# Pacing of the embedding-row gathers on the GpSimd queue, from tile 1 on

A Trainium2 kernel in raw Bass, reviewed for correctness before it was run.

## The reference

~~~python
import numpy as np
import jax
import jax.numpy as jnp
def _softmax(x, axis=-1):
    return jax.nn.softmax(x, axis=axis)
def _gelu(x):
    return jax.nn.gelu(x, approximate=True)
def _silu(x):
    return jax.nn.silu(x)
def _sigmoid(x):
    return jax.nn.sigmoid(x)
def _layernorm(x, axis=-1, eps=1e-05):
    m = jnp.mean(x, axis=axis, keepdims=True)
    v = jnp.var(x, axis=axis, keepdims=True)
    return (x - m) / jnp.sqrt(v + eps)
def _scatter_add(tgt, idx, src, axis=0):
    return tgt.at[idx].add(src)
def _segment_sum(src, seg, n):
    return jax.ops.segment_sum(src, seg, n)
kernel_name = 'mk_dlrm_tower_d1_rec_r8_aae74c'
def setup_inputs(seed: int=0):
    np.random.seed(seed)
    _w = jnp.asarray
    def _rec_inputs():
        import jax
        import jax.numpy as jnp
        _tk = jax.random.key(seed)
        dense_ctx = jax.random.normal(jax.random.fold_in(_tk, 190), (512, 16), jnp.float32)
        ids = jnp.stack([jax.random.randint(jax.random.fold_in(_tk, 200 + f), (512,), 0, v, jnp.int32) for f, v in enumerate([12500, 12500, 1000, 125000, 12500, 125000, 1000, 1000, 12500, 1000, 1250, 12500, 125000, 125000, 1250, 125000, 1000, 12500, 1250, 125000, 12500, 1250, 125000, 1250, 1250, 1250])], axis=1)
        tbl_0 = 0.05 * jax.random.normal(jax.random.fold_in(_tk, 500 + 0), (12500, 32), jnp.float32)
        tbl_1 = 0.05 * jax.random.normal(jax.random.fold_in(_tk, 500 + 1), (12500, 32), jnp.float32)
        tbl_2 = 0.05 * jax.random.normal(jax.random.fold_in(_tk, 500 + 2), (1000, 32), jnp.float32)
        tbl_3 = 0.05 * jax.random.normal(jax.random.fold_in(_tk, 500 + 3), (125000, 32), jnp.float32)
        tbl_4 = 0.05 * jax.random.normal(jax.random.fold_in(_tk, 500 + 4), (12500, 32), jnp.float32)
        tbl_5 = 0.05 * jax.random.normal(jax.random.fold_in(_tk, 500 + 5), (125000, 32), jnp.float32)
        tbl_6 = 0.05 * jax.random.normal(jax.random.fold_in(_tk, 500 + 6), (1000, 32), jnp.float32)
        tbl_7 = 0.05 * jax.random.normal(jax.random.fold_in(_tk, 500 + 7), (1000, 32), jnp.float32)
        tbl_8 = 0.05 * jax.random.normal(jax.random.fold_in(_tk, 500 + 8), (12500, 32), jnp.float32)
        tbl_9 = 0.05 * jax.random.normal(jax.random.fold_in(_tk, 500 + 9), (1000, 32), jnp.float32)
        tbl_10 = 0.05 * jax.random.normal(jax.random.fold_in(_tk, 500 + 10), (1250, 32), jnp.float32)
        tbl_11 = 0.05 * jax.random.normal(jax.random.fold_in(_tk, 500 + 11), (12500, 32), jnp.float32)
        tbl_12 = 0.05 * jax.random.normal(jax.random.fold_in(_tk, 500 + 12), (125000, 32), jnp.float32)
        tbl_13 = 0.05 * jax.random.normal(jax.random.fold_in(_tk, 500 + 13), (125000, 32), jnp.float32)
        tbl_14 = 0.05 * jax.random.normal(jax.random.fold_in(_tk, 500 + 14), (1250, 32), jnp.float32)
        tbl_15 = 0.05 * jax.random.normal(jax.random.fold_in(_tk, 500 + 15), (125000, 32), jnp.float32)
        tbl_16 = 0.05 * jax.random.normal(jax.random.fold_in(_tk, 500 + 16), (1000, 32), jnp.float32)
        tbl_17 = 0.05 * jax.random.normal(jax.random.fold_in(_tk, 500 + 17), (12500, 32), jnp.float32)
        tbl_18 = 0.05 * jax.random.normal(jax.random.fold_in(_tk, 500 + 18), (1250, 32), jnp.float32)
        tbl_19 = 0.05 * jax.random.normal(jax.random.fold_in(_tk, 500 + 19), (125000, 32), jnp.float32)
        tbl_20 = 0.05 * jax.random.normal(jax.random.fold_in(_tk, 500 + 20), (12500, 32), jnp.float32)
        tbl_21 = 0.05 * jax.random.normal(jax.random.fold_in(_tk, 500 + 21), (1250, 32), jnp.float32)
        tbl_22 = 0.05 * jax.random.normal(jax.random.fold_in(_tk, 500 + 22), (125000, 32), jnp.float32)
        tbl_23 = 0.05 * jax.random.normal(jax.random.fold_in(_tk, 500 + 23), (1250, 32), jnp.float32)
        tbl_24 = 0.05 * jax.random.normal(jax.random.fold_in(_tk, 500 + 24), (1250, 32), jnp.float32)
        tbl_25 = 0.05 * jax.random.normal(jax.random.fold_in(_tk, 500 + 25), (1250, 32), jnp.float32)
        _rk = jax.random.fold_in(_tk, 7)
        W_top1 = 0.0606339 * jax.random.normal(jax.random.fold_in(_tk, 801), (272, 512), jnp.float32)
        W_top2 = 0.0441942 * jax.random.normal(jax.random.fold_in(_tk, 802), (512, 256), jnp.float32)
        W_top3 = 0.0625 * jax.random.normal(jax.random.fold_in(_tk, 803), (256, 1), jnp.float32)
        b_top1 = jnp.zeros((512,), jnp.float32)
        b_top2 = jnp.zeros((256,), jnp.float32)
        return (dense_ctx, ids, tbl_0, tbl_1, tbl_2, tbl_3, tbl_4, tbl_5, tbl_6, tbl_7, tbl_8, tbl_9, tbl_10, tbl_11, tbl_12, tbl_13, tbl_14, tbl_15, tbl_16, tbl_17, tbl_18, tbl_19, tbl_20, tbl_21, tbl_22, tbl_23, tbl_24, tbl_25, W_top1, b_top1, W_top2, b_top2, W_top3)
    dense_ctx, ids, tbl_0, tbl_1, tbl_2, tbl_3, tbl_4, tbl_5, tbl_6, tbl_7, tbl_8, tbl_9, tbl_10, tbl_11, tbl_12, tbl_13, tbl_14, tbl_15, tbl_16, tbl_17, tbl_18, tbl_19, tbl_20, tbl_21, tbl_22, tbl_23, tbl_24, tbl_25, W_top1, b_top1, W_top2, b_top2, W_top3 = _rec_inputs()
    def _L0_rec_setup():
        import jax, jax.numpy as jnp
        import numpy as np
        M_FIELDS = 26
        H1 = 128
        H2 = 128
        BATCH = 256
        EMB_K = 32
        def _cin_layer(x_prev, x0, W, b):
            return jnp.einsum('bik,bjk,hij->bhk', x_prev, x0, W) + b[None, :, None]
        key = jax.random.key(seed)
        k0, k1, k2, k3, k4 = jax.random.split(key, 5)
        inputs = jax.random.normal(k0, (BATCH, M_FIELDS, EMB_K), dtype=jnp.float32)
        W1 = jax.random.normal(k1, (H1, M_FIELDS, M_FIELDS), dtype=jnp.float32) * 0.05
        b1 = jax.random.normal(k2, (H1,), dtype=jnp.float32) * 0.05
        W2 = jax.random.normal(k3, (H2, H1, M_FIELDS), dtype=jnp.float32) * 0.05
        b2 = jax.random.normal(k4, (H2,), dtype=jnp.float32) * 0.05
        return {'inputs': inputs, 'W1': W1, 'b1': b1, 'W2': W2, 'b2': b2}
    _L0_rec_all = _L0_rec_setup()
    _L0_rec_in = {k: v for k, v in _L0_rec_all.items() if k in ('W1', 'b1', 'W2', 'b2')}
    del _L0_rec_all
    return {'dense_ctx': dense_ctx, 'ids': ids, 'tbl_0': tbl_0, 'tbl_1': tbl_1, 'tbl_2': tbl_2, 'tbl_3': tbl_3, 'tbl_4': tbl_4, 'tbl_5': tbl_5, 'tbl_6': tbl_6, 'tbl_7': tbl_7, 'tbl_8': tbl_8, 'tbl_9': tbl_9, 'tbl_10': tbl_10, 'tbl_11': tbl_11, 'tbl_12': tbl_12, 'tbl_13': tbl_13, 'tbl_14': tbl_14, 'tbl_15': tbl_15, 'tbl_16': tbl_16, 'tbl_17': tbl_17, 'tbl_18': tbl_18, 'tbl_19': tbl_19, 'tbl_20': tbl_20, 'tbl_21': tbl_21, 'tbl_22': tbl_22, 'tbl_23': tbl_23, 'tbl_24': tbl_24, 'tbl_25': tbl_25, 'W_top1': W_top1, 'b_top1': b_top1, 'W_top2': W_top2, 'b_top2': b_top2, 'W_top3': W_top3, 'L0_rec_W1': _L0_rec_in['W1'], 'L0_rec_b1': _L0_rec_in['b1'], 'L0_rec_W2': _L0_rec_in['W2'], 'L0_rec_b2': _L0_rec_in['b2']}
def reference(dense_ctx, ids, tbl_0, tbl_1, tbl_2, tbl_3, tbl_4, tbl_5, tbl_6, tbl_7, tbl_8, tbl_9, tbl_10, tbl_11, tbl_12, tbl_13, tbl_14, tbl_15, tbl_16, tbl_17, tbl_18, tbl_19, tbl_20, tbl_21, tbl_22, tbl_23, tbl_24, tbl_25, W_top1, b_top1, W_top2, b_top2, W_top3, L0_rec_W1, L0_rec_b1, L0_rec_W2, L0_rec_b2):
    import jax
    import jax.numpy as jnp
    def _L0_rec_ref(inputs, W1, b1, W2, b2):
        import jax, jax.numpy as jnp
        import numpy as np
        M_FIELDS = 26
        H1 = 128
        H2 = 128
        BATCH = 256
        EMB_K = 32
        def _cin_layer(x_prev, x0, W, b):
            return jnp.einsum('bik,bjk,hij->bhk', x_prev, x0, W) + b[None, :, None]
        x1 = _cin_layer(inputs, inputs, W1, b1)
        x2 = _cin_layer(x1, inputs, W2, b2)
        res = jnp.concatenate([x1, x2], axis=1)
        return jnp.sum(res, axis=-1)
    e = jnp.stack([tbl_0[ids[:, 0]], tbl_1[ids[:, 1]], tbl_2[ids[:, 2]], tbl_3[ids[:, 3]], tbl_4[ids[:, 4]], tbl_5[ids[:, 5]], tbl_6[ids[:, 6]], tbl_7[ids[:, 7]], tbl_8[ids[:, 8]], tbl_9[ids[:, 9]], tbl_10[ids[:, 10]], tbl_11[ids[:, 11]], tbl_12[ids[:, 12]], tbl_13[ids[:, 13]], tbl_14[ids[:, 14]], tbl_15[ids[:, 15]], tbl_16[ids[:, 16]], tbl_17[ids[:, 17]], tbl_18[ids[:, 18]], tbl_19[ids[:, 19]], tbl_20[ids[:, 20]], tbl_21[ids[:, 21]], tbl_22[ids[:, 22]], tbl_23[ids[:, 23]], tbl_24[ids[:, 24]], tbl_25[ids[:, 25]]], axis=1)
    z = _L0_rec_ref(e, L0_rec_W1, L0_rec_b1, L0_rec_W2, L0_rec_b2)
    z = z.reshape(z.shape[0], -1)
    h = jnp.concatenate([z, dense_ctx], axis=1)
    h = jnp.maximum(h @ W_top1 + b_top1, 0.0)
    h = jnp.maximum(h @ W_top2 + b_top2, 0.0)
    y = h @ W_top3
    return y
_drawn_inputs = setup_inputs
def setup_inputs(seed=0):
    import zlib
    import numpy as np
    out = dict(_drawn_inputs(seed))
    spreads = {'b_top1': (0.0, 2.0), 'b_top2': (0.0, 0.8)}
    factors = {'tbl_0': 8.0,
     'tbl_1': 8.0,
     'tbl_2': 8.0,
     'tbl_3': 8.0,
     'tbl_4': 8.0,
     'tbl_5': 8.0,
     'tbl_6': 8.0,
     'tbl_7': 8.0,
     'tbl_8': 8.0,
     'tbl_9': 8.0,
     'tbl_10': 8.0,
     'tbl_11': 8.0,
     'tbl_12': 8.0,
     'tbl_13': 8.0,
     'tbl_14': 8.0,
     'tbl_15': 8.0,
     'tbl_16': 8.0,
     'tbl_17': 8.0,
     'tbl_18': 8.0,
     'tbl_19': 8.0,
     'tbl_20': 8.0,
     'tbl_21': 7.922,
     'tbl_22': 8.0,
     'tbl_23': 8.0,
     'tbl_24': 8.0,
     'tbl_25': 8.0,
     'L0_rec_W1': 8.0,
     'L0_rec_W2': 4.005,
     'dense_ctx': 5.365}
    for name, (base, spread) in spreads.items():
        noise = np.random.default_rng([zlib.crc32(name.encode()), seed]).standard_normal(out[name].shape)
        drawn = base * np.exp(spread * noise) if base else spread * noise
        out[name] = jnp.asarray(drawn.astype(out[name].dtype))
    for name, factor in factors.items():
        out[name] = (out[name] * factor).astype(out[name].dtype)
    return out
~~~

## The kernel before

This version passed the check below.

Parts that the change does not touch are left out, as marked.

~~~python
from contextlib import ExitStack
import numpy as np
import concourse.bass as bass
from concourse import mybir
F32 = mybir.dt.float32
I32 = mybir.dt.int32
ALU = mybir.AluOpType
ACT = mybir.ActivationFunctionType
P = 128
EMB = 32
FIELDS = 26
NB, NA = 8, 10
A0 = 2 * NB
SHIFTS = NA // 2
WRAP = SHIFTS - 1
PB = [sum(2 * (NB - e) for e in range(d)) for d in range(NB + 1)]
PA = PB[NB]
PHALF = PA + SHIFTS * NA
PONE = PHALF + NA // 2
PBC = PONE + 1
PAIRS = PBC + NB * NB
assert PONE == P - 1 and A0 + NA == FIELDS
ONE = FIELDS
JW = FIELDS + 1
J1 = NA + 1
H = 128
BATCH = 512
TILES = BATCH // P
QUADS = 4
GROUPS = P // QUADS
GSTEP = 8
STEPS = GROUPS // GSTEP
GBANK = 4
NBANK = GBANK * QUADS
NSTEP = GSTEP * QUADS
GPROD = 4
PRODS = GROUPS // GPROD
COL_B = PAIRS
COL_A = COL_B + A0
PCOLS = COL_A + NA + WRAP
M1 = PAIRS - P + A0
X_A = PAIRS
X_CB = X_A + A0 * NA
X_AB = X_CB + NB * NB
X_AC = X_AB + NA * NB
X_BC = X_AC + NA * NB
WCOLS = X_BC + NB * NB
CROSS_A = A0 * NA
CROSS_B = NB * NB + 2 * NA * NB
GRAM = NA // 2
GSLOTS = 3
BANDS = [(64, 0, 3, 0), (96, 3, 3, 0), (0, 6, 2, 1), (32, 8, 2, 1)]
K1 = 96 + A0
ORDER = [2, 6, 7, 9, 16, 10, 14, 0, 1, 3, 4, 5, 8, 11, 12, 13, 18, 23, 15, 17, 19, 20, 21, 22, 24, 25]
PARTS = [(0, A0, COL_B), (A0, 23, COL_A), (23, FIELDS, COL_A + 23 - A0)]
PACE = [0, 0, 0, 0, 0, 1, 1, 2, 3, 4, 5, 6, 7, 8, 9, 9, 10, 12, 13, 14, 16, 17]
PAUSES = [(0, 9), (0, 12), (0, 15), (1, 21), (2, 25)]
SMALL = [0, 1, 2, 3, 4, 5, 6, 16, 17]
CHUNKS = [8, 8, 8, 8, 8, 10, 10, 10, 10]
MAXC = max(CHUNKS)
SPLACE = [EMB * sum(CHUNKS[:e]) for e in range(len(SMALL) + 1)]
PICKS = [(0, 2), (2, 4), (4, 5), (5, 6), (6, 7), (7, 8), (8, 9)]
SHALF = 5
CROWS = P
CBITS = 7
PICKED = [7, 7, 7, 7]
FIRST = [sum(PICKED[:t]) for t in range(TILES + 1)]
NEEDS = [[sum(SMALL[e0] < PARTS[part][1] for e0, _ in PICKS[:n]) for part in range(3)] for n in PICKED]
def gathered(t, part):
    return [f for f in range(*PARTS[part][0:2]) if f not in SMALL[:PICKS[PICKED[t] - 1][1]]]
LOOKED = {1: [(), (), (0, 1), (2, 3), (4, 5, 6)], 2: [(0,), (1, 2), (3, 4), (5, 6), ()]}
WARM = 22
D_CTX = 16
N_TOP1 = 512
N_TOP2 = 256
MT1 = N_TOP1 // P
MT2 = N_TOP2 // P
RING = [3, 4, 5, 0, 1, 2]
W2PARTS = [(0, 8), (8, 16), (16, 26)]
SETUP = [("fold", j, 4) for j in range(0, A0, 4)] + [("fold", j, 2) for j in range(A0, FIELDS, 2)]
SETUP += [("ctB", x, 2) for x in range(0, A0, 2)]
SETUP += [("ctA", x, min(3, NA - x)) for x in range(0, NA, 3)]
SETUP += [("v0", j, min(4, FIELDS - j)) for j in range(A0, FIELDS, 4)]
SETUP += [("v1", x, min(4, NA - x)) for x in range(0, NA, 4)]
SETUP += [("v0", j, 4) for j in range(0, A0, 4)]
DONE = {kind: q + 1 for q, (kind, first, n) in enumerate(SETUP)}
FOLDS = DONE["fold"]
CROSSES = DONE["ctA"]
HIGH = CROSSES + 3
J2 = list(range(A0, FIELDS)) + list(range(A0))
HOME = [RING[q % len(RING)] for q in range(CROSSES)] + [0, 1, 2] + [3, 4, 0] + [3, 4, 0, 2]
FREE = [max([p + 1 for p in range(q) if HOME[p] == HOME[q]], default=0) for q in range(len(SETUP))]
BEHIND = {1: 0, 2: 1, 3: 2, 4: 3, 5: 4, 6: 5, 7: 6}
def dlrm_tower(nc, io, tables, out):
    with ExitStack() as ctx:
        def sb(name, shape, dt=F32):
            return ctx.enter_context(nc.sbuf_tensor(name, shape, dt))
        def sem(name):
            return ctx.enter_context(nc.semaphore(name))
        w1p = sb("w1p", [P, 2, WCOLS])
        w1t = sb("w1t", [P, 2, 1 + GSLOTS, H])
        w2t = sb("w2t", [P, FIELDS, H])
        wt1 = sb("wt1", [P, 2, N_TOP1])
        wt1c = sb("wt1c", [D_CTX, N_TOP1])
        wt2 = sb("wt2", [P, MT1, N_TOP2])
        vec = sb("vec", [P, 9])
        dctx = sb("dctx", [D_CTX, BATCH])
        ident = sb("ident", [P, P])
        quad = sb("quad", [P, QUADS])
        b2x32 = sb("b2x32", [P, 1])
        w1s = sb("w1s", [P, WCOLS])
        z1w = sb("z1w", [P, 1 + GSLOTS, H])
        ct_a = sb("ct_a", [P, NA, CROSS_A])
        ct_b = sb("ct_b", [P, A0, CROSS_B])
        fold_b = sb("fold_b", [P, A0, P])
        fold_a = sb("fold_a", [P, NA, PAIRS])
        v0 = sb("v0", [P, FIELDS, H])
        v1 = sb("v1", [P, GRAM, H])
        idx = sb("idx", [P, TILES, FIELDS], I32)
        idb = sb("idb", [P, 2, len(SMALL) * P], I32)
        onehot = idb[:].bitcast(F32)
        place_of = sb("place_of", [P, 1], I32)
        placef_of = sb("placef_of", [P, 1])
        chunk_no = sb("chunk_no", [P, MAXC], I32)
        chunkf = sb("chunkf", [P, MAXC])
        small = sb("small", [P, SPLACE[-1]])
        part_of = sb("part_of", [P, TILES, FIELDS], I32)
        partf = sb("partf", [P, TILES, FIELDS])
        chosen = sb("chosen", [P, TILES, len(SMALL), MAXC])
        picked = w1p[:, 0, 0:512]
        rows = [sb(f"rows{t}", [P, FIELDS, EMB]) for t in range(TILES)]
        prod = sb("prod", [P, GROUPS, PCOLS])
        diag = sb("diag", [P, GROUPS, QUADS, JW])
        t0 = sb("t0", [P, JW, P])
        t1 = sb("t1", [P, GRAM + GSLOTS, P])
        z = [sb(f"z{i}", [P, P]) for i in range(2)]
        h1 = sb("h1", [P, MT1, P])
        ones = h1[:, 0, :]
        h2 = sb("h2", [P, MT2, P])
        y = sb("y", [1, BATCH])
        bank = [ctx.enter_context(nc.psum_tensor(f"bank{i}", [P, 512], F32)) for i in range(8)]
        Z1, Z2 = bank[2], bank[1]
        L1 = [bank[3], bank[4], bank[5], bank[0]]
        L2, L3 = bank[1:3], bank[5]
        factors = [bank[6][:].rearrange("p (g f) -> p g f", f=A0),
                   bank[7][:, 0:GROUPS * NA].rearrange("p (g f) -> p g f", f=NA)]
        def slot_of(j):
            return (j + NB) % A0
        def home(q):
            return bank[HOME[q]]
        def arrive(pick):
            return bank[7 - pick % 2]
        s_idx = sem("s_idx")
        s_got = [[sem(f"s_got{t}_{part}") for part in range(3)] for t in range(TILES)]
        s_w1p, s_w1t, s_vec, s_wt = (sem(n) for n in ("s_w1p", "s_w1t", "s_vec", "s_wt"))
        s_idb = [sem(f"s_idb{t}") for t in range(TILES)]
        s_small = [sem(f"s_small{i}") for i in range(2)]
        s_w2 = [sem(f"s_w2{i}") for i in range(len(W2PARTS))]
        s_iota = sem("s_iota")
        s_oh = sem("s_oh")
        s_ch = sem("s_ch")
        s_em = sem("s_em")
        s_pick = sem("s_pick")
        s_sum = sem("s_sum")
        s_diag = sem("s_diag")
        s_late = sem("s_late")
        s_ident = sem("s_ident")
        s_w1s = sem("s_w1s")
        s_z1w = sem("s_z1w")
        s_pad = sem("s_pad")
        s_dv = sem("s_dv")
        s_cross = sem("s_cross")
        s_su = sem("s_su")
        s_sf = sem("s_sf")
        s_turn = [sem(f"s_turn{i}") for i in range(3)]
        s_dup = sem("s_dup")
        s_fac = [sem(f"s_fac{i}") for i in range(3)]
        s_pa = sem("s_pa")
        s_pb = sem("s_pb")
        s_m0 = sem("s_m0")
        s_m1 = sem("s_m1")
        s_e0 = sem("s_e0")
        s_e1 = sem("s_e1")
        s_eg = sem("s_eg")
        s_z1 = sem("s_z1")
        s_z2 = sem("s_z2")
        s_z1s = sem("s_z1s")
        s_z2s = sem("s_z2s")
        s_l1 = sem("s_l1")
        s_h1 = sem("s_h1")
        s_l2 = sem("s_l2")
        s_h2 = sem("s_h2")
        s_l3 = sem("s_l3")
        s_y = sem("s_y")
        s_out = sem("s_out")
        def bands(s):
            m1 = bank[3 * (s % 2) + 2]
            n = slice(s * NSTEP, (s + 1) * NSTEP)
            return [(t1[p0:p0 + A0, GRAM + slot:GRAM + slot + nb, n],
                     m1[64:64 + A0, 0:NSTEP * J1].rearrange("p (n j) -> p j n", n=NSTEP)[:, b:b + nb])
                    for p0, b, nb, slot in BANDS]
        block = ctx.enter_context(nc.Block())
        @block.sync
        def _(sp):
            sp.dma_start(idx[:], io["ids"]).then_inc(s_idx, 16)
            sp.dma_start(idb[:, 0, :], on_all(io["idt"], 0)).then_inc(s_idb[0], 16)
            sp.dma_start(small[:, 0:SPLACE[SHALF]], io["small"][:, 0:SPLACE[SHALF]]).then_inc(s_small[0], 16)
            sp.dma_start(small[:, SPLACE[SHALF]:], io["small"][:, SPLACE[SHALF]:]).then_inc(s_small[1], 16)
            (j0, j1), got = W2PARTS[-1], s_w2[-1]
            sp.dma_start(w2t[:, j0:j1, :], io["w2t"][:, j0:j1, :]).then_inc(got, 16)
            sp.dma_start(idb[:, 1, :], on_all(io["idt"], 1)).then_inc(s_idb[1], 16)
            sp.wait_ge(s_m0, 1)
            sp.dma_start(w1t[:], io["w1t"]).then_inc(s_w1t, 16)
            sp.wait_ge(s_m0, 2)
            sp.dma_start(wt1[:], io["W_top1"][0:2 * H, :].rearrange("(c p) n -> p c n", p=P)).then_inc(s_wt, 16)
            sp.dma_start(wt1c[:], io["W_top1"][2 * H:2 * H + D_CTX, :]).then_inc(s_wt, 16)
            sp.wait_ge(s_m0, 3)
            sp.dma_start(wt2[:], io["W_top2"].rearrange("(c p) n -> p c n", p=P)).then_inc(s_wt, 16)
            for t in range(2, TILES):
                sp.wait_ge(s_em, FIRST[t - 1])
                sp.dma_start(idb[:, t % 2, :], on_all(io["idt"], t)).then_inc(s_idb[t], 16)
            sp.wait_ge(s_y, TILES)
            sp.dma_start(out.rearrange("(o b) c -> o (b c)", o=1), y[:]).then_inc(s_out, 16)
            sp.wait_ge(s_out, 16)
        @block.gpsimd
        def _(pool):
            nc.gpsimd.memset(ones, 1.0).then_inc(s_ident, 1)
            pool.wait_ge(s_ident, 1)
            nc.gpsimd.affine_select(out=ident[:], in_=ones, compare_op=ALU.is_equal, fill=0.0, base=0,
                                    pattern=[[-1, P]], channel_multiplier=1).then_inc(s_ident, 1)
            nc.gpsimd.iota(place_of[:], pattern=[[0, 1]], base=0, channel_multiplier=1).then_inc(s_iota, 1)
            nc.gpsimd.iota(chunk_no[:], pattern=[[1, MAXC]], base=0, channel_multiplier=0).then_inc(s_iota, 1)
            pool.wait_ge(s_idx, 16)
            issued = 0
            for t in range(TILES):
                for part in range(len(PARTS)):
                    for n, f in enumerate(gathered(t, part)):
                        if issued < len(PACE) and PACE[issued]:
                            pool.wait_ge(s_sf, PACE[issued])
                        issued += 1
                        pool.indirect_dma_start(
                            rows[t][:, f, :], None, tables[f],
                            bass.IndirectOffsetOnAxis(ap=idx[:, t, f:f + 1], axis=0)).then_inc(s_got[t][part], 16)
                        if issued >= len(PACE) and (part, f) in PAUSES:
                            for p in range(part):
                                pool.wait_ge(s_got[t][p], 16 * len(gathered(t, p)))
                            pool.wait_ge(s_got[t][part], 16 * (n + 1))
        @block.tensor
        def _(pe):
            pe.wait_ge(s_ident, 2)
            for _ in range(WARM):
                nc.tensor.matmul(bank[7][:, 0:P], ident[:], ident[:], start=True, stop=True)
            def look_up(t, pick):
                e0, e1 = PICKS[pick]
                ps = arrive(pick)
                if pick == 0:
                    pe.wait_ge(s_oh, t + 1)
                if t == 0 and e0 in (0, SHALF):
                    pe.wait_ge(s_small[e0 // SHALF], 16)
                if t and pick == 0:
                    pe.wait_ge(s_pb, t * PRODS)
                if t or pick >= 2:
                    pe.wait_ge(s_pick, FIRST[t] + pick - 1)
                for e in range(e0, e1):
                    c = slice(SPLACE[e] - SPLACE[e0], SPLACE[e + 1] - SPLACE[e0])
                    mm = nc.tensor.matmul(ps[:, c], onehot[:, t % 2, e * P:(e + 1) * P],
                                          small[:, SPLACE[e]:SPLACE[e + 1]], start=True, stop=True)
                mm.then_inc(s_em, 1)
            def make(q):
                kind, x0, n = SETUP[q]
                ps = home(q)
                if FREE[q]:
                    pe.wait_ge(s_sf, FREE[q])
                if kind == "fold":
                    if x0 == 0:
                        pe.wait_ge(s_w1s, 1)
                    for i, (j0, j1) in enumerate(W2PARTS):
                        if x0 == j0:
                            pe.wait_ge(s_w2[i], 16)
                    width = P if x0 < A0 else PAIRS
                    for i in range(n):
                        mm = nc.tensor.matmul(ps[:, i * width:(i + 1) * width], w2t[:, x0 + i, :], w1s[:, 0:width],
                                              start=True, stop=True)
                elif kind == "ctB":
                    c0 = X_CB if x0 < NB else X_AB
                    for i in range(n):
                        mm = nc.tensor.matmul(ps[:, i * CROSS_B:(i + 1) * CROSS_B], w2t[:, x0 + i, :],
                                              w1s[:, c0:c0 + CROSS_B], start=True, stop=True)
                elif kind == "ctA":
                    for i in range(n):
                        mm = nc.tensor.matmul(ps[:, i * CROSS_A:(i + 1) * CROSS_A], w2t[:, A0 + x0 + i, :],
                                              w1s[:, X_A:X_A + CROSS_A], start=True, stop=True)
                elif kind == "v0":
                    if x0 in (0, A0):
                        pe.wait_ge(s_cross, 1 if x0 else 2)
                    for i in range(n):
                        j = x0 + i
                        weights = fold_a[:, j - A0, 0:P] if j >= A0 else fold_b[:, slot_of(j), :]
                        mm = nc.tensor.transpose(ps[:, i * H:(i + 1) * H], weights, ident[:])
                elif kind == "v1":
                    for i in range(n):
                        mm = nc.tensor.transpose(ps[0:64, i * H:(i + 1) * H], fold_a[:, x0 + i, P:PAIRS], ident[:])
                mm.then_inc(s_su, 1)
            def step(t, s):
                b0 = 3 * (s % 2)
                if s == 0:
                    pe.wait_ge(s_pa, 2 * t + 1)
                    if t == 0:
                        pe.wait_ge(s_late, 1)
                        pe.wait_ge(s_sf, CROSSES - 4)
                    pe.wait_ge(s_diag, (t + 1) * len(PARTS) - 1)
                if s == STEPS // 2:
                    pe.wait_ge(s_pa, 2 * t + 2)
                if t == 0 and s == 1:
                    pe.wait_ge(s_sf, CROSSES)
                if s >= 2:
                    pe.wait_ge(s_e0, t * STEPS + s - 1)
                for g in range(GSTEP):
                    G = s * GSTEP + g
                    if G % GPROD == 0:
                        pe.wait_ge(s_pb, t * PRODS + G // GPROD + 1)
                    if t and s == 0 and g == GBANK:
                        pe.wait_ge(s_h2, t * MT2)
                    m0 = bank[b0 + g // GBANK][:].rearrange("p (g r j) -> p g r j", g=GBANK, r=QUADS)
                    mm = nc.tensor.matmul(m0[:, g % GBANK, :, 0:JW], prod[:, G, 0:P], diag[:, G, :, :], start=True, stop=True)
                mm.then_inc(s_m0, 1)
                if t == 0 and s == 0:
                    pe.wait_ge(s_sf, CROSSES - 3)
                if t and s == 1:
                    pe.wait_ge(s_y, t)
                if s >= 2:
                    pe.wait_ge(s_e1, t * STEPS + s - 1)
                    pe.wait_ge(s_eg, t * STEPS + s - 1)
                for g in range(GSTEP):
                    G = s * GSTEP + g
                    m1 = bank[b0 + 2][0:M1, 0:NSTEP * J1].rearrange("p (g r j) -> p g r j", g=GSTEP, r=QUADS)
                    mm = nc.tensor.matmul(m1[:, g], prod[:, G, P:P + M1], diag[:, G, :, A0:], start=True, stop=True)
                mm.then_inc(s_m1, 1)
            def z2(j0, j1, end=False):
                for j in range(j0, j1):
                    mm = nc.tensor.matmul(Z2[:, 0:P], v0[:, J2[j], :], t0[:, J2[j], :], start=j == 0,
                                          stop=end and j == j1 - 1)
                if end:
                    mm.then_inc(s_z2, 1)
            def z2_low(t, end):
                pe.wait_ge(s_e1, (t + 1) * STEPS)
                for x in range(GRAM):
                    mm = nc.tensor.matmul(Z2[:, 0:P], v1[:, x, :], t1[:, x, :], start=False, stop=end and x == GRAM - 1)
                if end:
                    mm.then_inc(s_z2, 1)
            def z1():
                nc.tensor.matmul(Z1[:, 0:P], z1w[:, 0, :], t0[:, ONE, :], start=True, stop=False)
                for x in range(GSLOTS):
                    mm = nc.tensor.matmul(Z1[:, 0:P], z1w[0:K1, 1 + x, :], t1[0:K1, GRAM + x, :], start=False,
                                          stop=x == GSLOTS - 1)
                mm.then_inc(s_z1, 1)
            def chunk(m):
                return slice(m * P, (m + 1) * P)
            def layer1(t):
                for m in range(MT1):
                    if m == MT1 - 1:
                        pe.wait_ge(s_z2s, t + 1)
                    nc.tensor.matmul(L1[m][:, 0:P], wt1c[:, chunk(m)], dctx[:, t * P:(t + 1) * P], start=True, stop=False)
                for m in range(MT1):
                    nc.tensor.matmul(L1[m][:, 0:P], wt1[:, 1, chunk(m)], z[1][:], start=False, stop=False)
                pe.wait_ge(s_z1s, t + 1)
                for m in range(MT1):
                    mm = nc.tensor.matmul(L1[m][:, 0:P], wt1[:, 0, chunk(m)], z[0][:], start=False, stop=True)
                    mm.then_inc(s_l1, 1)
            def layer2(t):
                for c in range(MT1):
                    pe.wait_ge(s_h1, t * MT1 + c + 1)
                    for m in range(MT2):
                        mm = nc.tensor.matmul(L2[m][:, 0:P], wt2[:, c, chunk(m)], h1[:, c, :], start=c == 0,
                                              stop=c == MT1 - 1)
                        if c == MT1 - 1:
                            mm.then_inc(s_l2, 1)
            def layer3(t):
                for c in range(MT2):
                    pe.wait_ge(s_h2, t * MT2 + c + 1)
                    mm = nc.tensor.matmul(L3[0:1, 0:P], vec[:, 7 + c:8 + c], h2[:, c, :], start=c == 0, stop=c == MT2 - 1)
                mm.then_inc(s_l3, 1)
            for q in range(CROSSES):
                make(q)
                if q in BEHIND:
                    look_up(0, BEHIND[q])
            for s in range(STEPS):
                step(0, s)
            look_up(1, 0)
            look_up(1, 1)
            pe.wait_ge(s_e0, STEPS - 1)
            pe.wait_ge(s_e1, STEPS - 1)
            pe.wait_ge(s_eg, STEPS - 1)
            for q in range(CROSSES, HIGH):
                make(q)
            pe.wait_ge(s_e0, STEPS)
            for q in range(HIGH, DONE["v1"]):
                make(q)
            pe.wait_ge(s_sf, HIGH)
            z2(0, NA)
            look_up(1, 2)
            look_up(1, 3)
            for q in range(DONE["v1"], len(SETUP)):
                make(q)
            look_up(1, 4)
            look_up(1, 5)
            pe.wait_ge(s_sf, DONE["v1"])
            z2_low(0, False)
            look_up(1, 6)
            pe.wait_ge(s_sf, len(SETUP))
            z2(NA, FIELDS, True)
            pe.wait_ge(s_eg, STEPS)
# ... lines 413 to 418 left out
            layer2(0)
            for t in range(1, TILES):
                more = t < TILES - 1
                for s in range(STEPS):
                    step(t, s)
# ... lines 424 to 429 left out
                j0 = 0
                for pick in LOOKED[t][STEPS] if more else ():
                    z2(j0, j0 + 7)
                    j0 += 7
# ... lines 434 to 439 left out
                layer2(t)
            layer3(TILES - 1)
        @block.scalar
        def _(act):
            act.dma_start(w1p[:], io["w1p"]).then_inc(s_w1p, 16)
            for i, (j0, j1) in enumerate(W2PARTS[:-1]):
                act.dma_start(w2t[:, j0:j1, :], io["w2t"][:, j0:j1, :]).then_inc(s_w2[i], 16)
            act.dma_start(vec[:], io["vec"]).then_inc(s_vec, 16)
            act.dma_start(dctx[:], io["dctx"]).then_inc(s_vec, 16)
            def take(q):
                kind, x0, n = SETUP[q]
                ps = home(q)
                act.wait_ge(s_su, q + 1)
                if kind == "fold" and x0 < A0:
                    ins = nc.scalar.copy(fold_b[:, slot_of(x0):slot_of(x0) + n, :].rearrange("p j q -> p (j q)"),
                                         ps[:, 0:n * P])
# ... lines 456 to 464 left out
                elif kind == "v1":
# ... lines 466 to 468 left out
                    ins = nc.scalar.copy(v1[64:P, slot:slot + n // 2, :], src[:, 1:n:2, :])
                ins.then_inc(s_sf, 1)
            def evict(t):
                for s in range(STEPS):
                    b0 = 3 * (s % 2)
                    act.wait_ge(s_m0, t * STEPS + s + 1)
                    if s == 0 and t:
                        act.wait_ge(s_z1, t)
                    n0 = s * NSTEP
# ... lines 478 to 481 left out
                    ins.then_inc(s_e0, 1)
                    if s == 0 and t:
                        copy_y(t - 1)
                    act.wait_ge(s_m1, t * STEPS + s + 1)
# ... lines 486 to 491 left out
                    low(0, slice(GRAM, GRAM + 1), slice(NA, J1)).then_inc(s_e1, 1)
                    if t == 0 and s < STEPS - 1:
                        put_bands(s)
            def put_bands(s):
                for dst, src in bands(s):
                    ins = nc.scalar.copy(dst, src)
                ins.then_inc(s_eg, 1)
            def spread(t, part):
                f0, f1, col = PARTS[part]
                act.wait_ge(s_turn[part], t + 1)
                for r in range(QUADS):
                    ins = nc.scalar.activation(diag[:, :, r, f0:f1], prod[:, :, col:col + f1 - f0], ACT.Identity,
                                               scale=quad[:, r:r + 1])
                ins.then_inc(s_diag, 1)
            def take_factor(t, part):
                f0, f1, col = PARTS[part]
                act.wait_ge(s_turn[part], t + 1)
                act.wait_ge(s_pick, FIRST[t + 1] - (part == 0))
                nc.scalar.copy(factors[part][:, :, 0:f1 - f0], prod[:, :, col:col + f1 - f0]).then_inc(s_fac[part], 1)
                if part == 1:
                    nc.scalar.copy(prod[:, :, COL_A + NA:COL_A + NA + WRAP],
                                   prod[:, :, COL_A:COL_A + WRAP]).then_inc(s_dup, 1)
# ... lines 514 to 536 left out
            put_bands(STEPS - 1)
            for q in range(HIGH, len(SETUP)):
                take(q)
            act.wait_ge(s_vec, 32)
            for t in range(TILES):
                more = t < TILES - 1
                if t:
                    evict(t)
                if more and t == 0:
                    take_factor(t + 1, 0)
                if more:
                    spread(t + 1, 0)
                if more and t:
                    take_factor(t + 1, 0)
                if more:
                    take_factor(t + 1, 1)
                if more and t:
                    spread(t + 1, 1)
                act.wait_ge(s_z2, t + 1)
                nc.scalar.activation(z[1][:], Z2[:, 0:P], ACT.Identity, bias=b2x32[:, 0:1]).then_inc(s_z2s, 1)
                act.wait_ge(s_z1, t + 1)
                nc.scalar.copy(z[0][:], Z1[:, 0:P]).then_inc(s_z1s, 1)
                if more and t == 0:
                    spread(t + 1, 1)
                relu1(t)
                if more:
                    spread(t + 1, 2)
                relu2(t)
            copy_y(TILES - 1)
        @block.vector
        def _(dve):
# ... lines 568 to 574 left out
            link(nc.vector.memset(quad[:], 0.0))
            link(nc.vector.memset(diag[:, :, :, PARTS[2][0]:JW], 0.0))
            linked()
            for r in range(QUADS):
                nc.vector.memset(quad[32 * r:32 * r + 32, r:r + 1], 1.0)
                link(nc.vector.memset(diag[32 * r:32 * r + 32, :, r, ONE], 1.0))
            def one_hot(t):
                dve.wait_ge(s_idb[t], 16)
                link(nc.vector.tensor_scalar(idb[:, t % 2, :], idb[:, t % 2, :], CROWS - 1, None, ALU.bitwise_and))
                linked()
                nc.vector.tensor_scalar(onehot[:, t % 2, :], idb[:, t % 2, :], placef_of[:, 0:1], None,
                                        ALU.is_equal).then_inc(s_oh, 1)
            link(nc.vector.memset(t1[:, GRAM:GRAM + GSLOTS, :], 0.0))
# ... lines 588 to 591 left out
            dve.wait_ge(s_idx, 16)
            link(nc.vector.tensor_scalar(part_of[:], idx[:], CBITS, None, ALU.logical_shift_right))
            linked()
            link(nc.vector.tensor_copy(partf[:], part_of[:]))
            dve.wait_ge(s_w1p, 16)
            nc.vector.tensor_tensor(w1s[:], w1p[:, 0, :], w1p[:, 1, :], ALU.add).then_inc(s_w1s, 1)
            linked()
            for e0, e1 in ((0, SMALL.index(A0)), (SMALL.index(A0), len(SMALL))):
                f0, n = SMALL[e0], e1 - e0
                ins = nc.vector.tensor_tensor(chosen[:, :, e0:e1, :],
                                              with_dims(partf[:, 0, f0:f0 + 1], (FIELDS, TILES), (1, n), (0, MAXC)),
                                              with_dims(chunkf[:], (0, TILES), (0, n), (1, MAXC)), ALU.is_equal)
            ins.then_inc(s_ch, 1)
            one_hot(0)
            def pick(t, i):
                e0, e1 = PICKS[i]
                n, cs = e1 - e0, CHUNKS[e0]
                width = n * EMB * cs
                if t == 0 and i == 0:
                    dve.wait_ge(s_ch, 1)
                dve.wait_ge(s_em, FIRST[t] + i + 1)
# ... lines 613 to 618 left out
                dve.wait_ge(s_pick, FIRST[t] + i + 1)
                nc.vector.tensor_reduce(rows[t][:, SMALL[e0]:SMALL[e0] + n, :],
                                        picked[:, 0:width].rearrange("p (f k c) -> p f k c", f=n, c=cs),
                                        mybir.AxisListType.X, ALU.add).then_inc(s_sum, 1)
            def turn(t, part):
                f0, f1, col = PARTS[part]
                dve.wait_ge(s_got[t][part], 16 * len(gathered(t, part)))
                dve.wait_ge(s_sum, FIRST[t] + NEEDS[t][part])
                if t and part == 0:
                    dve.wait_ge(s_m1, t * STEPS)
                nc.vector.transpose(prod[:, :, col:col + f1 - f0].rearrange("p g f -> p f g"),
                                    rows[t][:, f0:f1, :]).then_inc(s_turn[part], 1)
            def first_factors(part):
                f0, f1, col = PARTS[part]
                dve.wait_ge(s_turn[part], 1)
                nc.vector.tensor_copy(factors[part][:, :, 0:f1 - f0], prod[:, :, col:col + f1 - f0]).then_inc(s_fac[part], 1)
                if part == 1:
                    nc.vector.tensor_copy(prod[:, :, COL_A + NA:COL_A + NA + WRAP],
                                          prod[:, :, COL_A:COL_A + WRAP]).then_inc(s_dup, 1)
# ... lines 638 to 645 left out
            def products(t):
                f0, f1, col = PARTS[2]
                if t:
                    lows(t, 0)
# ... lines 650 to 662 left out
            def take_bands(t, s):
                if t and s == 0:
                    dve.wait_ge(s_z1, t)
                dve.wait_ge(s_m1, t * STEPS + s + 1)
# ... lines 667 to 669 left out
            def add(terms, second, last):
                if second:
                    linked()
                for dest, *term in terms:
                    if term[second] is not None:
                        ins = nc.vector.tensor_tensor(dest, dest, term[second], ALU.add)
                if last:
                    ins.then_inc(s_cross, 1)
                else:
                    link(ins)
            linked()
            for i in range(PICKED[0]):
                pick(0, i)
            dve.wait_ge(s_vec, 32)
            nc.vector.tensor_scalar(b2x32[:], vec[:, 0:1], float(EMB), None, ALU.mult).then_inc(s_pad, 1)
            turn(0, 0)
            first_factors(0)
# ... lines 687 to 690 left out
            one_hot(1)
            dve.wait_ge(s_sf, DONE["ctB"])
            terms = last_terms(fold_a, ct_b)
            add(terms, 0, False)
            add(terms, 1, True)
            dve.wait_ge(s_sf, DONE["ctA"])
            terms = low_terms(fold_b, ct_a, ct_b)
            add(terms, 0, False)
# ... lines 699 to 734 left out
def on_all(ids, t):
    n = len(SMALL) * P
    return bass.AP(tensor=ids.tensor, offset=ids.offset + t * n, ap=[[0, P], [1, n]])
def with_dims(ap, *dims):
    return bass.AP(tensor=ap.tensor, offset=ap.offset, ap=[list(ap.ap[0])] + [list(d) for d in dims])
def last_terms(fold_a, ct_b):
    terms = []
    side = NB * CROSS_B + X_AC - X_AB - (X_AB - X_CB)
    for d in range(NB):
        n = NB - d
        ab = X_AB - X_CB
        terms.append((with_dims(fold_a[:, 0, PB[d]:], (n, 2), (PAIRS, NA), (1, n)),
                      with_dims(ct_b[:, d, ab:], (side, 2), (NB, NA), (CROSS_B + 1, n)),
                      with_dims(ct_b[:, 0, ab + d:], (side, 2), (NB, NA), (CROSS_B + 1, n)) if d else None))
    terms.append((with_dims(fold_a[:, 0, PBC:], (PAIRS, NA), (NB, NB), (1, NB)),
                  with_dims(ct_b[:, 0, X_AC - X_CB:], (NB, NA), (CROSS_B, NB), (1, NB)),
                  with_dims(ct_b[:, NB, 0:], (NB, NA), (1, NB), (CROSS_B, NB))))
    return terms
def low_terms(fold_b, ct_a, ct_b):
    terms = []
    side = NB * CROSS_B + X_BC - X_AB
    for d in range(NB):
        n = NB - d
        terms.append((with_dims(fold_b[:, 0, PB[d]:], (NB * P + n, 2), (P, NB), (1, n)),
                      with_dims(ct_b[:, d, 0:], (side, 2), (NB, NB), (CROSS_B + 1, n)),
                      with_dims(ct_b[:, 0, d:], (side, 2), (NB, NB), (CROSS_B + 1, n)) if d else None))
    for d in range(SHIFTS + 1):
        col = PA + d * NA
        for i, n, up in ((0, NA - d, d), (NA - d, d, d - NA)):
            if d == SHIFTS:
                n = n if i == 0 else 0
            if n:
                terms.append((with_dims(fold_b[:, 0, col + i:], (P, A0), (1, n)),
                              with_dims(ct_a[:, i + up, i:], (NA, A0), (CROSS_A + 1, n)),
                              with_dims(ct_a[:, i, i + up:], (NA, A0), (CROSS_A + 1, n)) if d else None))
    return terms
def products_low(eng, prod, factor, g0, groups):
# ... lines 772 to 787 left out
def pair_columns():
    cols = [None] * WCOLS
    for d in range(NB):
        for c in range(2):
# ... lines 792 to 801 left out
    for at, outer, inner in blocks:
        for k, (i, l) in enumerate((i, l) for i in outer for l in inner):
            cols[at + k] = (i, l)
    return cols
def layouts(inputs):
# ... lines 807 to 809 left out
    small = np.zeros((CROWS, SPLACE[-1]), np.float32)
    for e, j in enumerate(SMALL):
        table = np.zeros((CHUNKS[e] * CROWS, EMB), np.float32)
        rows = np.asarray(inputs[f"tbl_{ORDER[j]}"])
        table[0:len(rows)] = rows
        small[:, SPLACE[e]:SPLACE[e + 1]] = table.reshape(CHUNKS[e], CROWS, EMB).transpose(1, 2, 0).reshape(CROWS, -1)
    cols = pair_columns()
    w1p = np.zeros((P, 2, WCOLS), np.float32)
    for c, pair in enumerate(cols):
        if pair is None:
            w1p[:, 0, c] = f["L0_rec_b1"]
            continue
# ... lines 822 to 834 left out
    return {
        "ids": ids.reshape(TILES, P, FIELDS).transpose(1, 0, 2),
        "idt": ids[:, SMALL].reshape(TILES, P, len(SMALL)).transpose(0, 2, 1).reshape(1, -1),
        "small": small,
        "w1p": w1p,
        "w1t": w1t,
        "w2t": W2.transpose(1, 2, 0),
        "vec": vec,
        "dctx": f["dense_ctx"].reshape(TILES, QUADS, GROUPS, D_CTX).transpose(3, 0, 2, 1).reshape(D_CTX, BATCH),
        "W_top1": f["W_top1"],
        "W_top2": f["W_top2"],
    }
def kernel(**inputs):
# ... lines 848 to 853 left out
    for name, a in laid.items():
        a = np.ascontiguousarray(a)
        arrays[f"in_{name}_dram"] = a
        aps[name] = nc.dram_tensor(f"in_{name}_dram", a.shape, mybir.dt.from_np(a.dtype), kind="ExternalInput").ap()
    out = nc.dram_tensor("out_0_dram", (BATCH, 1), F32, kind="ExternalOutput").ap()
# ... lines 859 to 862 left out
~~~

## The change

The change replaces the hand-placed `PAUSES` and the tail of `PACE` with a sliding window over the indirect gathers. All gathers are flattened into one list, `GATHERS`. Tile 0 keeps its pacing by `s_sf`, and each later gather is issued once the gather `WINDOW` places before it has arrived. The aim is a steady three gathers in flight, instead of bursts followed by full drains.

~~~diff
--- before.py
+++ after.py
@@ -52,10 +52,10 @@
 BANDS = [(64, 0, 3, 0), (96, 3, 3, 0), (0, 6, 2, 1), (32, 8, 2, 1)]
 K1 = 96 + A0
 ORDER = [2, 6, 7, 9, 16, 10, 14, 0, 1, 3, 4, 5, 8, 11, 12, 13, 18, 23, 15, 17, 19, 20, 21, 22, 24, 25]
 PARTS = [(0, A0, COL_B), (A0, 23, COL_A), (23, FIELDS, COL_A + 23 - A0)]
-PACE = [0, 0, 0, 0, 0, 1, 1, 2, 3, 4, 5, 6, 7, 8, 9, 9, 10, 12, 13, 14, 16, 17]
-PAUSES = [(0, 9), (0, 12), (0, 15), (1, 21), (2, 25)]
+PACE = [0, 0, 0, 0, 0, 1, 1, 2, 3, 4, 5, 6, 7, 8, 9, 9, 10]
+WINDOW = 3
 SMALL = [0, 1, 2, 3, 4, 5, 6, 16, 17]
 CHUNKS = [8, 8, 8, 8, 8, 10, 10, 10, 10]
 MAXC = max(CHUNKS)
 SPLACE = [EMB * sum(CHUNKS[:e]) for e in range(len(SMALL) + 1)]
@@ -67,8 +67,9 @@
 FIRST = [sum(PICKED[:t]) for t in range(TILES + 1)]
 NEEDS = [[sum(SMALL[e0] < PARTS[part][1] for e0, _ in PICKS[:n]) for part in range(3)] for n in PICKED]
 def gathered(t, part):
     return [f for f in range(*PARTS[part][0:2]) if f not in SMALL[:PICKS[PICKED[t] - 1][1]]]
+GATHERS = [(t, part, n, f) for t in range(TILES) for part in range(3) for n, f in enumerate(gathered(t, part))]
 LOOKED = {1: [(), (), (0, 1), (2, 3), (4, 5, 6)], 2: [(0,), (1, 2), (3, 4), (5, 6), ()]}
 WARM = 22
 D_CTX = 16
 N_TOP1 = 512
@@ -230,22 +231,18 @@
                                     pattern=[[-1, P]], channel_multiplier=1).then_inc(s_ident, 1)
             nc.gpsimd.iota(place_of[:], pattern=[[0, 1]], base=0, channel_multiplier=1).then_inc(s_iota, 1)
             nc.gpsimd.iota(chunk_no[:], pattern=[[1, MAXC]], base=0, channel_multiplier=0).then_inc(s_iota, 1)
             pool.wait_ge(s_idx, 16)
-            issued = 0
-            for t in range(TILES):
-                for part in range(len(PARTS)):
-                    for n, f in enumerate(gathered(t, part)):
-                        if issued < len(PACE) and PACE[issued]:
-                            pool.wait_ge(s_sf, PACE[issued])
-                        issued += 1
-                        pool.indirect_dma_start(
-                            rows[t][:, f, :], None, tables[f],
-                            bass.IndirectOffsetOnAxis(ap=idx[:, t, f:f + 1], axis=0)).then_inc(s_got[t][part], 16)
-                        if issued >= len(PACE) and (part, f) in PAUSES:
-                            for p in range(part):
-                                pool.wait_ge(s_got[t][p], 16 * len(gathered(t, p)))
-                            pool.wait_ge(s_got[t][part], 16 * (n + 1))
+            for k, (t, part, n, f) in enumerate(GATHERS):
+                if k < len(PACE):
+                    if PACE[k]:
+                        pool.wait_ge(s_sf, PACE[k])
+                else:
+                    tile, p, i, _ = GATHERS[k - WINDOW]
+                    pool.wait_ge(s_got[tile][p], 16 * (i + 1))
+                pool.indirect_dma_start(
+                    rows[t][:, f, :], None, tables[f],
+                    bass.IndirectOffsetOnAxis(ap=idx[:, t, f:f + 1], axis=0)).then_inc(s_got[t][part], 16)
         @block.tensor
         def _(pe):
             pe.wait_ge(s_ident, 2)
             for _ in range(WARM):
~~~

## The check

The check is the build for the chip, then a run in the instruction-level simulator with its race detector on. The run must end, and the outputs must be finite and agree with the reference within bounds. The ways it can end:

A. it passes
B. a data race: two accesses to the same memory (SBUF, PSUM or DRAM) that nothing orders, a PSUM bank conflict among them
C. a semaphore race: a wait that different increments can meet, or an increment or clear that is not ordered with a wait and can change what the wait sees
D. deadlock or hang: instructions wait on each other for ever, whether the build finds the cycle, the simulator stops, or the run times out
E. NaN or inf turns up in an output or on the way
F. wrong values: finite, but they differ from the reference by more than the check allows
G. a read of memory that was never written or still holds another tile's data, or an access out of bounds
H. the build refuses the kernel: no space, an operand or instruction that the hardware rules do not allow, or a check of the builder such as low-precision accumulation
I. the chip stops the program with an error

## The review, before the run

**Counts.** `PICKED` is 7 for every tile and `PICKS[6][1]` is 9, so every `SMALL` field is excluded from gathering. `gathered` gives fields 7..15 for part 0 (9), 18..22 for part 1 (5) and 23..25 for part 2 (3). That is 17 gathers per tile and 68 in all. `PACE` now has 17 entries, exactly tile 0. The window rule starts at k = 17, and `k - WINDOW` is never negative.

**Window waits (least trusted place).** The line is `pool.wait_ge(s_got[tile][p], 16 * (i + 1))`. The semaphore is one per (tile, part), shared by all gathers of that part, and each adds 16.
- At k = 17 the reference is `GATHERS[14]` = (0, 2, 0, 23), so the wait is `s_got[0][2] >= 16`. By then k = 14, 15 and 16 have all been issued on that semaphore, which can reach 48. No earlier wait on Pool has retired any of the three.
- At k = 18 the wait is for 32 on the same semaphore, with the same 48 issued. At k = 19 it is for 48, which is the full count and unambiguous.
- At k = 20 the reference is (1, 0, 0, 7), so the wait is `s_got[1][0] >= 16` with k = 17, 18 and 19 issued on it, again 48 possible. The pattern recurs inside every part.

The value 16 is meant to say "gather k-3 has landed". It can equally be made of increments from k-2 or k-1. The Trainium skill, "DMA: Bandwidth & Descriptors", says that a DMA's 16 increments come from engines that finish independently. It adds that two in-flight DMAs on one semaphore can fill each other's count, and that each in-flight slot should have its own semaphore. Issue order on the Pool queue does not repair this, because completions on one queue are not ordered.

The old code avoided the problem. `pool.wait_ge(s_got[t][part], 16 * (n + 1))` ran just after gather n was issued, so it asked for everything issued so far on that semaphore. The lines for earlier parts waited for `16 * len(gathered(t, p))`, also a full count. Elsewhere the kernel splits semaphores in the same spirit: `s_small[0]`/`s_small[1]`, one `s_idb` per tile, one `s_w2` per part.

**Does the ambiguity corrupt data?** No. The window wait only throttles issue. The consumer, `turn`, waits for `16 * len(gathered(t, part))`, which needs all increments. The values would therefore be right; the fault is the ambiguous wait that a race detector looks for.

**Destination buffers.** `rows[t]` is a separate tensor per tile and each gather writes its own `f` column block. The DVE `tensor_reduce` writes only `SMALL` columns, which `gathered` excludes. Earlier issue of tile 1 gathers overwrites nothing in use. Safe.

**Index reads.** `idx` is loaded once and covered by `pool.wait_ge(s_idx, 16)`. DVE only reads it, into `part_of`. Safe.

**Deadlock.** Tile 0 pacing is the old prefix, ending at `s_sf` 10. That point falls in setup work that does not need the gathers. Every window wait asks for a count supplied by gathers already issued. No cycle.

**Totals.** Each `s_got[t][part]` still receives 144, 80 or 48 increments, matching `turn`. Safe.

**Build.** `GATHERS` is computed after `gathered`, `PARTS` and `TILES` exist. The operands of `indirect_dma_start` are unchanged, and no memory is added. Numerics are untouched.

**Remaining doubt.** The check might treat Pool-queue gathers as completing in order, or ignore waits that guard only issue. The careful full-count waits in the passing version argue against that.

Chances: A 9%, B 2%, C 85%, D 1%, E 0.5%, F 1%, G 0.5%, H 0.5%, I 0.5%.

Forecast: C.

## The result

The version failed with a semaphore race.

~~~text
SemaphoreRace: Pool (I-145) waits for semaphore $103 s_got0_2 >= 16, which can be met by Pool (I-134) (incremented it to 16) and also by Pool (I-142) (incremented it to 48): on hardware the wait may pass after either.
~~~

## The repair

A later version passed the same check. Against the failing version:

~~~diff
--- before.py
+++ after.py
@@ -47,34 +47,36 @@
 WCOLS = X_BC + NB * NB
 CROSS_A = A0 * NA
 CROSS_B = NB * NB + 2 * NA * NB
 GRAM = NA // 2
 GSLOTS = 3
 BANDS = [(64, 0, 3, 0), (96, 3, 3, 0), (0, 6, 2, 1), (32, 8, 2, 1)]
 K1 = 96 + A0
 ORDER = [2, 6, 7, 9, 16, 10, 14, 0, 1, 3, 4, 5, 8, 11, 12, 13, 18, 23, 15, 17, 19, 20, 21, 22, 24, 25]
 PARTS = [(0, A0, COL_B), (A0, 23, COL_A), (23, FIELDS, COL_A + 23 - A0)]
-PACE = [0, 0, 0, 0, 0, 1, 1, 2, 3, 4, 5, 6, 7, 8, 9, 9, 10]
+PACE = [0, 0, 0, 0, 0, 1, 1, 2, 3, 4, 5, 6, 7, 8, 9, 9, 10, 12, 13, 14]
 WINDOW = 3
 SMALL = [0, 1, 2, 3, 4, 5, 6, 16, 17]
 CHUNKS = [8, 8, 8, 8, 8, 10, 10, 10, 10]
 MAXC = max(CHUNKS)
 SPLACE = [EMB * sum(CHUNKS[:e]) for e in range(len(SMALL) + 1)]
 PICKS = [(0, 2), (2, 4), (4, 5), (5, 6), (6, 7), (7, 8), (8, 9)]
 SHALF = 5
 CROWS = P
 CBITS = 7
 PICKED = [7, 7, 7, 7]
 FIRST = [sum(PICKED[:t]) for t in range(TILES + 1)]
 NEEDS = [[sum(SMALL[e0] < PARTS[part][1] for e0, _ in PICKS[:n]) for part in range(3)] for n in PICKED]
 def gathered(t, part):
     return [f for f in range(*PARTS[part][0:2]) if f not in SMALL[:PICKS[PICKED[t] - 1][1]]]
-GATHERS = [(t, part, n, f) for t in range(TILES) for part in range(3) for n, f in enumerate(gathered(t, part))]
+GATHERS = [(t, part, f) for t in range(TILES) for part in range(3) for f in gathered(t, part)]
+def in_ring(k):
+    return sum(t > 0 and i % WINDOW == k % WINDOW for i, (t, _, _) in enumerate(GATHERS[:k]))
 LOOKED = {1: [(), (), (0, 1), (2, 3), (4, 5, 6)], 2: [(0,), (1, 2), (3, 4), (5, 6), ()]}
 WARM = 22
 D_CTX = 16
 N_TOP1 = 512
 N_TOP2 = 256
 MT1 = N_TOP1 // P
 MT2 = N_TOP2 // P
 RING = [3, 4, 5, 0, 1, 2]
 W2PARTS = [(0, 8), (8, 16), (16, 26)]
@@ -146,19 +148,20 @@
         factors = [bank[6][:].rearrange("p (g f) -> p g f", f=A0),
                    bank[7][:, 0:GROUPS * NA].rearrange("p (g f) -> p g f", f=NA)]
         def slot_of(j):
             return (j + NB) % A0
         def home(q):
             return bank[HOME[q]]
         def arrive(pick):
             return bank[7 - pick % 2]
         s_idx = sem("s_idx")
-        s_got = [[sem(f"s_got{t}_{part}") for part in range(3)] for t in range(TILES)]
+        s_got0 = [sem(f"s_got0_{part}") for part in range(3)]
+        s_got = [sem(f"s_got{i}") for i in range(WINDOW)]
         s_w1p, s_w1t, s_vec, s_wt = (sem(n) for n in ("s_w1p", "s_w1t", "s_vec", "s_wt"))
         s_idb = [sem(f"s_idb{t}") for t in range(TILES)]
         s_small = [sem(f"s_small{i}") for i in range(2)]
         s_w2 = [sem(f"s_w2{i}") for i in range(len(W2PARTS))]
         s_iota = sem("s_iota")
         s_oh = sem("s_oh")
         s_ch = sem("s_ch")
         s_em = sem("s_em")
         s_pick = sem("s_pick")
@@ -226,28 +229,28 @@
         @block.gpsimd
         def _(pool):
             nc.gpsimd.memset(ones, 1.0).then_inc(s_ident, 1)
             pool.wait_ge(s_ident, 1)
             nc.gpsimd.affine_select(out=ident[:], in_=ones, compare_op=ALU.is_equal, fill=0.0, base=0,
                                     pattern=[[-1, P]], channel_multiplier=1).then_inc(s_ident, 1)
             nc.gpsimd.iota(place_of[:], pattern=[[0, 1]], base=0, channel_multiplier=1).then_inc(s_iota, 1)
             nc.gpsimd.iota(chunk_no[:], pattern=[[1, MAXC]], base=0, channel_multiplier=0).then_inc(s_iota, 1)
             pool.wait_ge(s_idx, 16)
-            for k, (t, part, n, f) in enumerate(GATHERS):
+            for k, (t, part, f) in enumerate(GATHERS):
                 if k < len(PACE):
                     if PACE[k]:
                         pool.wait_ge(s_sf, PACE[k])
                 else:
-                    tile, p, i, _ = GATHERS[k - WINDOW]
-                    pool.wait_ge(s_got[tile][p], 16 * (i + 1))
+                    pool.wait_ge(s_got[k % WINDOW], 16 * in_ring(k))
                 pool.indirect_dma_start(
                     rows[t][:, f, :], None, tables[f],
-                    bass.IndirectOffsetOnAxis(ap=idx[:, t, f:f + 1], axis=0)).then_inc(s_got[t][part], 16)
+                    bass.IndirectOffsetOnAxis(ap=idx[:, t, f:f + 1], axis=0)).then_inc(
+                        s_got[k % WINDOW] if t else s_got0[part], 16)
         @block.tensor
         def _(pe):
             pe.wait_ge(s_ident, 2)
             for _ in range(WARM):
                 nc.tensor.matmul(bank[7][:, 0:P], ident[:], ident[:], start=True, stop=True)
             def look_up(t, pick):
                 e0, e1 = PICKS[pick]
                 ps = arrive(pick)
                 if pick == 0:
@@ -613,19 +616,24 @@
                     picked[:, 0:width].rearrange("p (f k c) -> p f k c", f=n, c=cs),
                     arrive(i)[:, 0:width].rearrange("p (f k c) -> p f k c", f=n, c=cs),
                     with_dims(chosen[:, t, e0, 0:1], (MAXC, n), (0, EMB), (1, cs)), ALU.mult).then_inc(s_pick, 1)
                 dve.wait_ge(s_pick, FIRST[t] + i + 1)
                 nc.vector.tensor_reduce(rows[t][:, SMALL[e0]:SMALL[e0] + n, :],
                                         picked[:, 0:width].rearrange("p (f k c) -> p f k c", f=n, c=cs),
                                         mybir.AxisListType.X, ALU.add).then_inc(s_sum, 1)
             def turn(t, part):
                 f0, f1, col = PARTS[part]
-                dve.wait_ge(s_got[t][part], 16 * len(gathered(t, part)))
+                if t == 0:
+                    dve.wait_ge(s_got0[part], 16 * len(gathered(0, part)))
+                else:
+                    end = 1 + max(k for k, (tile, p, _) in enumerate(GATHERS) if (tile, p) == (t, part))
+                    for k in range(end, end + WINDOW):
+                        dve.wait_ge(s_got[k % WINDOW], 16 * in_ring(k))
                 dve.wait_ge(s_sum, FIRST[t] + NEEDS[t][part])
                 if t and part == 0:
                     dve.wait_ge(s_m1, t * STEPS)
                 nc.vector.transpose(prod[:, :, col:col + f1 - f0].rearrange("p g f -> p f g"),
                                     rows[t][:, f0:f1, :]).then_inc(s_turn[part], 1)
             def first_factors(part):
                 f0, f1, col = PARTS[part]
                 dve.wait_ge(s_turn[part], 1)
                 nc.vector.tensor_copy(factors[part][:, :, 0:f1 - f0], prod[:, :, col:col + f1 - f0]).then_inc(s_fac[part], 1)
~~~

## Which parts matter

Each of these was run through the same check:

- only the part of the repair at lines 56 to 56 (from `PACE = [0, 0, 0, 0, 0, 1, 1, 2, 3, 4, 5, 6, 7, 8, 9, 9, 10]`) of the failing version: failed with a semaphore race, as before
- only the part of the repair at lines 71 to 71 (from `GATHERS = [(t, part, n, f) for t in range(TILES) for part in range(3) `) of the failing version: was refused by the build ("ValueError: not enough values to unpack (expected 4, got 3) /   line 858, in kernel: dlrm_tower(nc, aps, [aps.get(f"tbl_{i}") for i in range(FIELDS)], out) /   line 228, in dlrm_tower: @block.gpsimd")
- only the part of the repair at lines 235 to 235 (from `for k, (t, part, n, f) in enumerate(GATHERS):`) of the failing version: was refused by the build ("ValueError: too many values to unpack (expected 3) /   line 856, in kernel: dlrm_tower(nc, aps, [aps.get(f"tbl_{i}") for i in range(FIELDS)], out) /   line 226, in dlrm_tower: @block.gpsimd")
- the repair without its part at lines 56 to 56 (from `PACE = [0, 0, 0, 0, 0, 1, 1, 2, 3, 4, 5, 6, 7, 8, 9, 9, 10]`) of the failing version: passed the check
- the repair without its part at lines 235 to 235 (from `for k, (t, part, n, f) in enumerate(GATHERS):`) of the failing version: was refused by the build ("ValueError: not enough values to unpack (expected 4, got 3) /   line 864, in kernel: dlrm_tower(nc, aps, [aps.get(f"tbl_{i}") for i in range(FIELDS)], out) /   line 229, in dlrm_tower: @block.gpsimd")

## Why

**The fault.** The window wait does not name one gather. It asks for

`pool.wait_ge(s_got[tile][p], 16 * (i + 1))`

The semaphore is shared by every gather of a (tile, part), because each gather ends in `.then_inc(s_got[t][part], 16)`. When the wait for `GATHERS[k - WINDOW]` runs, the two gathers issued after it have also been started, usually on the same semaphore.

**The arithmetic behind the message.** There are 17 gathers per tile: 9 in part 0, 5 in part 1 and 3 in part 2. `PACE` has 17 entries, so the window rule starts at k = 17.

- Its reference is `GATHERS[14]` = (0, 2, 0, 23), which gives a wait for `s_got0_2 >= 16`. This is the only wait for 16 on that semaphore: k = 18 asks for 32, k = 19 for 48, and the DVE's `turn` for 48. It is therefore the Pool wait I-145.
- Gathers 14, 15 and 16 were issued before it on `s_got0_2`, with no wait between them on any arrival. Together they bring it to 48.
- The value 16 can come from the first gather (I-134 "incremented it to 16") or from later ones (I-142 "incremented it to 48"). Nothing orders their completions, so the wait does not show that gather 14 has landed.

By the same count the fault repeats. Of the 51 window waits (k = 17 to 67), only the nine whose reference is the last gather of its part ask for a full count: references 16, 25, 30, 33, 42, 47, 50, 59 and 64. The other 42 are ambiguous in the same way. The tool reported only the first.

The passing version before waited for `16 * (n + 1)` just after issuing gather n, and for full counts of earlier parts. Each wait needed every increment issued so far on its semaphore.

**What the repair does.** The tile 1 to 3 gathers now increment `s_got[k % WINDOW]`, one of three semaphores. From k = 20 on, before issuing gather k, Pool waits for `16 * in_ring(k)`, which is everything issued so far on that ring; gathers 17 to 19 are the first on their rings and are paced by `s_sf`.

At k = 20, for example, only gather 17 has used `s_got[2]`, so 16 means gather 17 has landed. At most one gather per ring semaphore is open at a time, so no awaited value on a ring can be reached by different sets of gathers.

Tile 0 keeps per-part semaphores in `s_got0`, which only `turn` waits on, at full count. `turn` for later tiles waits on all three rings up to `end`. For tile 1 part 0 `end` is 26 and each ring must reach 48. A later gather cannot add to a ring early, because Pool itself first waits for that same value. This cures the ambiguity rather than hiding it from the checker.

**What has nothing to do with it.** The three extra `PACE` entries do not matter for the race. Alone they left the semaphore race in place, and the repair without them passed. In that run the waits at k = 17 to 19 ask for 0, since `in_ring` counts only tiles above 0.

The tuple change in `GATHERS` is bookkeeping. Alone, it and the loop part were each refused by the build for unpacking the wrong number of values, and so was the repair without the loop part. Those three runs say nothing about semaphores.

**Not settled.** The new semaphore declarations and the `turn` part were not run on their own. That the ring semaphores are the cure follows from the message, from the arithmetic, and from the pass without the `PACE` part. Whether the window of three paces better than the old pauses is not shown.

## On a chip

The wait can really pass early on a chip: the Trainium skill, "DMA: Bandwidth & Descriptors", says that two DMAs in flight on one semaphore can fill each other's count. By the code the harm would be small, because these waits only throttle issue, each gather writes its own columns of `rows[t]`, and `turn` waits for the full count; what may fail is the promise that gather k-3 has landed. No chip run is shown.

## The review in hindsight

The review was right, and its first worked count is the tool's message: at k = 17 "the wait is `s_got[0][2] >= 16`" with 48 already issued on that semaphore. The deciding step was to ask what else could supply the 16, and to note that "No earlier wait on Pool has retired any of the three."

Comparing the new wait with the old full-count waits confirmed that the earlier code had kept to a rule which the change dropped. The review also separated the two questions properly: `turn` still needs every increment, so values stay right and the letter is C rather than B or F.

It marked the k = 19 wait as unambiguous, which agrees with the arithmetic. No real flaw was found.

## What to carry to other kernels

When pacing changes from "drain everything issued" to "keep N in flight", list for each wait every increment that can be issued on that semaphore before the wait passes. If the sum exceeds the awaited value, and no earlier wait settles which of those DMAs have landed, different DMAs can meet the wait. Give each in-flight slot its own semaphore and wait for everything issued so far on that slot before using it again, as the ring of `WINDOW` semaphores does. A wait that only throttles, and guards no data, is still held to this by the checker.
